# A change to a kernel

A Trainium2 kernel in Tile for eight cores. Each change is traced through the code before it is run; then its result is given, and at the end why.

## The kernel

This version passes the check below. Parts that the changes do not touch are left out, as marked.

~~~python
import ml_dtypes
import numpy as np
import concourse.bass as bass
from concourse import mybir
AF = mybir.ActivationFunctionType
OP = mybir.AluOpType
AX = mybir.AxisListType
F32 = mybir.dt.float32
BF = mybir.dt.bfloat16
FP16 = mybir.dt.float16
I32 = mybir.dt.int32
F32R = mybir.dt.float32r
NPBF = ml_dtypes.bfloat16
N = 3327
T = 26
R = 416
NT = T * 128
HID = 341
GROUPS = [list(range(8))]
QT = [(0, 128), (128, 128), (256, 128), (384, 32)]
HC = [(0, 128), (128, 128), (256, 85)]
# ... lines 22 to 27 stand in the diff
def _tables():
    inv = 1.0 / 10000.0 ** (np.arange(0, 32, 2, dtype=np.float32) / 32)
    fr = np.outer(np.arange(NT, dtype=np.float32), inv)
    emb = np.concatenate([fr, fr], axis=-1)
    cos, sin = np.cos(emb).astype(np.float32), np.sin(emb).astype(np.float32)
# ... lines 33 to 54 left out
class _Blob:
    def __init__(self):
        self.parts, self.off, self.n = [], {}, 0
    def add(self, name, arr):
# ... lines 59 to 63 left out
        self.parts.append(full)
# ... lines 65 to 134 left out
def kernel(tc, ins, outs):
    nc = tc.nc
    out = outs[0]
    V, S, G, TE = nc.vector, nc.scalar, nc.gpsimd, nc.tensor
# ... lines 139 to 143 left out
    sb_cm = tc.tile_pool(name="sb", bufs=1)
    wk_cm = tc.tile_pool(name="wk", bufs=1)
    sb = sb_cm.__enter__()
    wk = wk_cm.__enter__()
    sbp = sb
    pa_cm = tc.tile_pool(name="pa", bufs=1)
    pa = pa_cm.__enter__()
# ... lines 151 to 163 left out
    An = pa1.tile([128, 4, NT], BF, name="An")
# ... lines 165 to 171 left out
    ga = sb.tile([128, 3, 2], BF, name="ga")
    nc.gpsimd.dma_start(ga[:], ins["L0_gnn_gat_a"][:, :, :].rearrange("k (s o) u -> o k (s u)", s=2))
    nc.gpsimd.dma_start(xb[0:127, T - 1, :], ins["x"][3200:N, :])
    adj = ins["adj"]
# ... lines 176 to 189 left out
    wgru, bgru = {}, {}
# ... lines 191 to 200 left out
    lnw = sb.tile([128, 2], BF, name="lnw")
# ... lines 202 to 224 left out
    idb, cenb, bidt, selqt, selut, selkt = (vb[n] for n in ("idb", "cen", "bid", "selq", "selu", "selk"))
    idl = vb["idb2"]
    selet, onesb, s12t = vb["sele"], vb["onesb"], vb["s12"]
    sel96t, nbt, idf = (vf[n] for n in ("sel96", "nb", "idf"))
# ... lines 229 to 231 left out
    AT = pa.tile([128, 432 * T], BF, name="AT")
    MT = pa.tile([128, 432 * T], BF, name="MT")
    ATv = AT[:, : T * R].rearrange("p (t r) -> p t r", r=R)
    MTv = MT[:, : T * R].rearrange("p (t r) -> p t r", r=R)
    ATd = AT[:].rearrange("p (t q) -> p t q", q=432)[:, :, :16]
    MTd = MT[:].rearrange("p (t q) -> p t q", q=432)[:, :, :16]
    hT = sb.tile([128, R], F32, name="hT")
    hThl = sb.tile([128, 2, R], BF, name="hThl")
# ... lines 240 to 243 left out
    uhl = pa.tile([128, T, 35], FP16, name="uhl")
    V.memset(uhl[:], 0.0)
    def split(hl, src, eng_hi):
        if eng_hi is S:
            S.copy(hl[:, 0, :], src)
        else:
            eng_hi.tensor_copy(hl[:, 0, :], src)
        V.tensor_tensor(hl[:, 1, :], src, hl[:, 0, :], OP.subtract)
    ps_cm = tc.tile_pool(name="ps1", bufs=6, space=bass.MemoryType.PSUM)
    ps = ps_cm.__enter__()
    def bank(dt=F32, n=512):
        return ps.tile([128, n], dt, name="b", tag="b")
    bu = ps.tile([128, 512], F32, name="bu", tag="bu", bufs=1)
    be = ps.tile([128, 512], F32, name="be", tag="be", bufs=1)
    st = pa.tile([128, T, 6], F32, name="st")
    mv = pa.tile([128, T, 2], F32, name="mv")
    rs = sb.tile([128, T], F32, name="rs")
    xTa = pa1.tile([128, T, 128], BF, name="xTa")
    def xgroup(t0, t1):
        b = bank(BF, 1024)
        for t in range(t0, t1):
            TE.transpose(b[:, (t - t0) * 128 : (t - t0) * 128 + 128], xb[:, t, :], idb)
        S.copy(xTa[:, t0:t1, :].rearrange("p a b -> p (a b)"), b[:, : (t1 - t0) * 128])
        for t in range(t0, t1):
# ... lines 268 to 275 stand in the diff
    b0 = bank(BF, 1024)
    for k in range(3):
# ... lines 278 to 301 stand in the diff
        eng.tensor_scalar(hn[:, t, :], xb[:, t, :], mv[:, t, 0:1], rs[:, t : t + 1], OP.subtract, OP.mult)
    def hweight(t, eng):
        b = bank()
        TE.matmul(b[:, :384], lhsT=xTa[:, t, :], rhs=rw16[:], start=True, stop=True)
        if eng is S:
            S.activation(hW[:, t, :], b[:, :384], AF.Copy, scale=rs[:, t : t + 1])
        else:
            V.tensor_scalar(hW[:, t, :], b[:, :384], rs[:, t : t + 1], None, OP.mult)
    def ablock(qt):
        r0, rn = QT[qt]
        step = 1024 // rn
        for t0 in range(0, T, step):
            n = min(step, T - t0)
            b = bank(BF, 1024)
            for j in range(n):
                TE.transpose(
                    b[:, j * rn : j * rn + rn], An[:rn, qt, (t0 + j) * 128 : (t0 + j) * 128 + 128], idb[:rn, :rn]
                )
            bv_ = b[:, : n * rn].rearrange("p (t r) -> p t r", r=rn)
            if n < 8:
# ... lines 322 to 328 stand in the diff
        )
    def eblock(qt):
        r0, rn = QT[qt]
        for t in range(T):
            TE.matmul(
                be[:35, r0 : r0 + rn],
                lhsT=uhl[:, t, :],
                rhs=MTv[:, t, r0 : r0 + rn],
# ... lines 337 to 348 stand in the diff
    V.tensor_tensor(mv[:, :, 1], st[:, :, 2], st[:, :, 5], OP.add)
    V.tensor_tensor(dmu[:], dmu[:], dmu[:], OP.mult)
    V.tensor_scalar(mv[:, :, 1], mv[:, :, 1], 1.0 / 128, None, OP.mult)
    V.scalar_tensor_tensor(mv[:, :, 1], dmu[:], 0.25, mv[:, :, 1], OP.mult, OP.add)
    V.tensor_scalar(mv[:, :, 0], mv[:, :, 0], 0.5, None, OP.mult)
    ugroup(0, 26)
# ... lines 355 to 392 stand in the diff
    dmb = dmt.unsqueeze(1).to_broadcast([128, T, 16])
    EG = pa.tile([6, 8, R + 4], FP16, name="EG")
    with tc.collective(replica_groups=GROUPS, shared_outs=[EG[:]], sems=1) as cc:
        (recv,) = cc.sems
        inc = cc.remote_dma_broadcast_einops(EG[0:3], eh[:], remote_sem=recv, repeat="R p f -> S p R f")
        inc += cc.remote_dma_broadcast_einops(EG[3:6], el[:], remote_sem=recv, repeat="R p f -> S p R f")
        cc.wait_inc(recv, inc, acquire=[EG[:]])
    hweight(0, S)
    hweight(1, V)
    S.copy(xTb[:], xTa[:, :, bass.ds(pid * 16, 16)])
    xTbf = xTb[:].rearrange("p a b -> p (a b)")
    bc_ = bank()
    TE.matmul(bc_[:, :R], lhsT=cenb, rhs=xTbf, start=True, stop=True)
    hs = pa.tile([128, R], F32, name="hs")
    S.square(hs[:], bc_[:, :R])
    hweight(2, S)
    hweight(3, V)
    bvx = bank()
    TE.matmul(bvx[:, :R], lhsT=oneso.bitcast(F32R), rhs=hs[:].bitcast(F32R), start=True, stop=True)
    S.activation(hs[:], bvx[:, :R], AF.Ln, bias=eps5[:])
    S.activation(hs[:], hs[:], AF.Exp, scale=-0.5)
    V.tensor_tensor(dgz[:], ATd, dmb, OP.mult)
# ... lines 415 to 422 stand in the diff
    V.tensor_tensor(lw[:, 1:2], lw[:, 1:2], lw[:, 0:1], OP.subtract)
    V.tensor_scalar(lw[:, 1:2], lw[:, 1:2], 1.0 / 31, None, OP.mult)
    bc = bank()
    TE.matmul(bc[:96, 0:2], lhsT=sel96t, rhs=lw[:], start=True, stop=True)
    lw96 = sb.tile([96, 2], F32, name="lw96")
    V.tensor_copy(lw96[:], bc[:96, 0:2])
    negc = sb.tile([96, 1], F32, name="negc")
    V.scalar_tensor_tensor(negc[:], lw96[:, 1:2], nbt, lw96[:, 0:1], OP.mult, OP.subtract)
    EGv = EG[:, :, :R].rearrange("k r (t q) -> k t r q", q=16)
    GA = An[:96, 0, :]
    GT = An[:, 1, : T * 96].rearrange("p (t b) -> p t b", b=96)
    chunks = [(j0, min(512, NT - j0)) for j0 in range(0, NT, 512)]
    def gchunk(j0, n):
        b = bank()
        TE.matmul(b[:96, :n], lhsT=s12t, rhs=EGv[:, j0 // 128 : (j0 + n) // 128], start=True, stop=True)
        ge = pa.tile([96, 512], F32, name="ge", bufs=3)
        V.tensor_scalar(ge[:, :n], b[:96, :n], negc[:], LNCAP, OP.add, OP.min)
        S.activation(GA[:, j0 : j0 + n], ge[:, :n], AF.Exp)
    def gtrans(j0, n):
        t0, m = j0 // 128, n // 128
# ... lines 443 to 467 stand in the diff
    TE.matmul(bo[:96, :R], lhsT=bidt, rhs=ind[:], start=True, stop=True)
    sm = pa.tile([96, R], F32, name="sm")
    V.tensor_scalar(sm[:], bs[:96, :R], 1e-30, None, OP.max)
    pw = pa.tile([96, R], I32, name="pw")
    V.tensor_scalar(pw[:], sm[:].bitcast(I32), 0x7F800000, None, OP.bitwise_and)
    V.tensor_scalar(pw[:], pw[:], -1, 0x7F000000, OP.mult, OP.add)
    oh = pa.tile([96, R], BF, name="oh")
    V.tensor_tensor(oh[:], bo[:96, :R], pw[:].bitcast(F32), OP.mult)
    on1 = pa.tile([96, R], BF, name="on1")
    S.copy(on1[:], bo[:96, :R])
    ohf = pa.tile([96, R], F32, name="ohf")
    V.tensor_tensor(ohf[:], sm[:], pw[:].bitcast(F32), OP.mult)
    S.activation(ohf[:], ohf[:], AF.Ln, scale=3.0)
    S.activation(ohf[:], ohf[:], AF.Exp, scale=-1.0)
    G.tensor_tensor(ohf[:], ohf[:], on1[:], OP.mult)
    ohl = pa.tile([96, 2, R], BF, name="ohl")
# ... lines 484 to 494 stand in the diff
    wT = {}
    for key, t in wgru.items():
        b = bank(BF, 1024)
        for g in range(3):
            TE.transpose(b[:, g * 128 : g * 128 + 128], t[:, g, :], idb)
# ... lines 500 to 517 stand in the diff
    hnf = hn[:].rearrange("p a b -> p (a b)")
    W3 = 3 * R
    def three(ap):
        return ap.rearrange("p (k r) -> p k r", k=3)
    PAb = [three(An[:, 3, i * W3 : i * W3 + W3].bitcast(FP16)) for i in range(2)] + [three(hnf[:, :W3])]
    pcb = [three(xbf[:, i * W3 : i * W3 + W3]) for i in range(2)] + [three(hnf[:, W3 : 2 * W3].bitcast(BF))]
    def mm_hl(dst, w, hl, start, stop):
        TE.matmul(dst, lhsT=w, rhs=hl[:, 0, :], start=start, stop=False)
        TE.matmul(dst, lhsT=w, rhs=hl[:, 1, :], start=False, stop=stop)
    p2_cm = tc.tile_pool(name="ps2", bufs=2, space=bass.MemoryType.PSUM)
    p2 = p2_cm.__enter__()
    es = [p2.tile([128, 512], F32, name=f"es{k}", tag=f"es{k}", bufs=1) for k in range(3)]
    def mbank():
        return p2.tile([128, 512], F32, name="m", tag="m", bufs=1)
# ... lines 532 to 537 left out
    def scale(k):
        b = mbank()
        TE.matmul(b[:, :R], lhsT=selst[:, k, :], rhs=ohl[:, 0, :], start=True, stop=False)
        TE.matmul(b[:, :R], lhsT=selst[:, k, :], rhs=ohl[:, 1, :], start=False, stop=True)
        S.copy(esc[:, k, :], b[:, :R])
    def diag_row():
        b = mbank()
        TE.matmul(b[:, :R], lhsT=onesb, rhs=dg[:].rearrange("p a b -> p (a b)"), start=True, stop=True)
        S.copy(dbc[:], b[:, :R])
    bg = {4: diag_row, 7: lambda: scale(0), 9: lambda: scale(1), 11: lambda: scale(2)}
    ewi, ewh, eb = wT["edge", "ih"], wT["edge", "hh"], gb["edge"]
    def e_hn():
        b = mbank()
        mm_hl(b[:, :R], ewh[:, 256:384], hThl, True, True)
        S.activation(ghb[:], b[:, :R], AF.Identity, scale=0.5, bias=eb[:, 3:4])
    def e_gate(i, dst):
        b = mbank()
        mm_hl(b[:, :R], ewh[:, 128 * i : 128 * i + 128], hThl, True, False)
        mm_hl(b[:, :R], ewi[:, 128 * i : 128 * i + 128], nshl, False, True)
        S.activation(dst[:], b[:, :R], AF.Tanh, scale=0.5, bias=eb[:, i : i + 1])
    def e_n():
        V.scalar_tensor_tensor(ghb[:], gtr[:], 1.0, ghb[:], OP.add, OP.mult)
        b = mbank()
        mm_hl(b[:, :R], ewi[:, 256:384], nshl, True, True)
        V.tensor_tensor(ghb[:], b[:, :R], ghb[:], OP.add)
    bg[13] = e_hn
    bg[15] = lambda: e_gate(0, gtr)
    bg[17] = lambda: e_gate(1, gtz)
    bg[19] = e_n
    bg[20] = lambda: S.activation(gnn[:], ghb[:], AF.Tanh, bias=eb[:, 2:3])
# ... lines 568 to 573 stand in the diff
        at = ATv[:, t, :]
        for k in range(3):
            P = p2.tile([128, 512], F32, name="P", tag="P", bufs=4)
            TE.matmul(
                P[:, :R],
# ... lines 579 to 583 left out
            if k == 2 and t % 8:
                V.tensor_tensor(PA[:, k, :], P[:, :R], at, OP.mult)
            else:
                S.copy(pc[:, k, :], P[:, :R])
                (G if k == 0 else V).tensor_tensor(PA[:, k, :], pc[:, k, :], at, OP.mult)
        PAs[t] = PA
    def gather_es(t):
        for k in (2, 1, 0):
            TE.matmul(
                es[k][:, :R],
                lhsT=hW[:, t, k * 128 : k * 128 + 128],
                rhs=PAs[t][:, k, :],
                start=t == 0,
                stop=t == T - 1,
            )
    products(0)
    products(1)
    for t in range(2, T):
# ... lines 602 to 610 stand in the diff
        V.tensor_tensor(esc[:, k, :], es[k][:, :R], esc[:, k, :], OP.mult)
    V.tensor_tensor(esT[:], esc[:, 0, :], esc[:, 1, :], OP.add)
    V.tensor_tensor(esT[:], esT[:], esc[:, 2, :], OP.add)
    split(eshl, esT[:], S)
    G.tensor_tensor(gnn[:], gnn[:], dbc[:], OP.mult)
    G.tensor_tensor(ed[:], gnn[:], xT[:], OP.add)
    G.tensor_scalar(dh[:], dbc[:], 0.5, None, OP.mult)
# ... lines 618 to 621 left out
    sb2_cm = tc.tile_pool(name="sb2", bufs=1)
    wk2_cm = tc.tile_pool(name="wk2", bufs=1)
    sb = sb2_cm.__enter__()
    wk = wk2_cm.__enter__()
    ps_cm = tc.tile_pool(name="ps3", bufs=8, space=bass.MemoryType.PSUM)
# ... lines 627 to 629 left out
    nhb, ntr, ntz, nnn = (wk.tile([128, R], F32, name=n) for n in ("nhb", "ntr", "ntz", "nnn"))
    wi, wh, bb = wT["node", "ih"], wT["node", "hh"], gb["node"]
    pr, pz, pn, pi = bank3(), bank3(), bank3(), bank3()
    mm_hl(pn[:, :R], wh[:, 256:384], hThl, True, True)
    mm_hl(pr[:, :R], wh[:, 0:128], hThl, True, False)
    mm_hl(pz[:, :R], wh[:, 128:256], hThl, True, False)
    wqT = sb.tile([128, 3, 128], BF, name="wqT")
    b = bank3(BF, 1024)
    for k in range(3):
        TE.transpose(b[:, k * 128 : k * 128 + 128], wqn[:, k, :], idl)
    TE.transpose(b[:, 384:392], rtn[:], idl[:8, :8])
    S.activation(nhb[:], pn[:, :R], AF.Identity, scale=0.5, bias=bb[:, 3:4])
# ... lines 642 to 644 left out
    S.activation(ntr[:], pr[:, :R], AF.Tanh, scale=0.5, bias=bb[:, 0:1])
    V.scalar_tensor_tensor(nhb[:], ntr[:], 1.0, nhb[:], OP.add, OP.mult)
    V.tensor_tensor(nhb[:], pi[:, :R], nhb[:], OP.add)
    S.activation(ntz[:], pz[:, :R], AF.Tanh, scale=0.5, bias=bb[:, 1:2])
    S.activation(nnn[:], nhb[:], AF.Tanh, bias=bb[:, 2:3])
# ... lines 650 to 652 left out
    V.tensor_tensor(ntr[:], hT[:], nnn[:], OP.subtract)
    G.tensor_tensor(tn[:], nnn[:], dbc[:], OP.mult)
# ... lines 655 to 661 left out
    w13T = {w: sb.tile([128, 8, 384], BF, name=w + "T") for w in ("w1", "w3")}
# ... lines 663 to 702 left out
    hh = sb.tile([128, R], F32, name="hh")
# ... lines 704 to 707 left out
    S.activation(r1[:], bv[:, :R], AF.Ln, bias=epst[:, 0:1])
    S.activation(r1[:], r1[:], AF.Exp, scale=-0.5)
# ... lines 710 to 712 left out
    for q, (r0, rn) in enumerate(QT):
        for i in range(2):
            TE.matmul(
                bvv[:rn, q * 64 : q * 64 + 64],
                lhsT=hhl[:, i, r0 : r0 + rn],
# ... lines 718 to 729 left out
    split(khl, k1[:], S)
    ksq = wk.tile([64, R], BF, name="ksq")
    S.square(ksq[:], k1[:])
    kst = sb.tile([97, 2, R + 2], BF, name="kst")
    G.memset(kst[0:96, :, R:], 0.0)
    G.memset(kst[96:97, :, :], 1.0)
    kn = sb.tile([97, 2, 1], F32, name="kn")
    for g in range(2):
# ... lines 738 to 740 left out
        S.copy(kst[0:96, g, :R], b[:96, :R])
        b = bank3()
        TE.matmul(b[:97, :R], lhsT=selut[0:64, g, :], rhs=ksq[:], start=True, stop=True)
        V.tensor_reduce(kn[96:97, g, :], b[96:97, :R], AX.X, OP.max)
    V.tensor_scalar(kst[96:97, :, R : R + 1], kn[96:97], 1.02, None, OP.mult)
    vs = sb.tile([128, 4, 2, 2, 32], BF, name="vs")
    for (pp, q0, q1) in ((128, 0, 3), (32, 3, 4)):
        src = bvv[:pp, q0 * 64 : q1 * 64].rearrange("p (q g d) -> p q g d", g=2, d=32)
        V.tensor_copy(vs[:pp, q0:q1, :, 0, :], src)
        V.tensor_tensor(vs[:pp, q0:q1, :, 1, :], src, vs[:pp, q0:q1, :, 0, :], OP.subtract)
    KR = sb.tile([97, 2, 8, R + 2], BF, name="KR")
# ... lines 752 to 763 stand in the diff
                inc += cc.remote_dma_broadcast_einops(
                    VG[:, q * 8 : q * 8 + rn // 16, g, 0:64],
                    vs[:rn, q, g, :, :].rearrange("p a b -> p (a b)"),
                    remote_sem=recv,
# ... lines 768 to 773 stand in the diff
    q1, q2 = ntr, ntz
    V.tensor_tensor(q1[:], bq[:, :R], cqt[:, 0, :], OP.mult)
    V.tensor_tensor(q2[:], bqr[:, :R], cqt[:, 1, :], OP.mult)
    V.tensor_tensor(q1[:], q1[:], q2[:], OP.add)
    qhl = sb.tile([128, 2, R], BF, name="qhl")
    split(qhl, q1[:], S)
# ... lines 780 to 782 left out
    for h in range(4):
# ... lines 784 to 786 left out
        S.copy(QS[0:96, h, :], b[:96, :R])
# ... lines 788 to 797 left out
    for h in range(4):
        b = bank3()
        TE.matmul(b[:97, :R], lhsT=selut[:, h, :], rhs=qsq[:], start=True, stop=True)
        bqn.append(b)
    V.tensor_reduce(kmx[96:97, :, 0], KR[96:97, :, :, R], AX.X, OP.max)
    V.tensor_scalar(kmx[96:97], kmx[96:97], -1.02 / 260, None, OP.mult)
    sev = sb.tile([97, 1], F32, name="sev")
    G.memset(sev[:], 7.0)
    for h in range(4):
        if h % 2:
            S.activation(QS[96:97, h, :], bqn[h][96:97, :R], AF.Identity, scale=kmx[96:97, h // 2, :], bias=sev[96:97])
        else:
            V.tensor_scalar(QS[96:97, h, :], bqn[h][96:97, :R], kmx[96:97, h // 2, :], 7.0, OP.mult, OP.add)
    for t0, t1 in ((0, 8), (8, 26)):
        for g in range(2):
            dst = KG[:, g, :].rearrange("p (t r q) -> p r t q", r=8, q=16)[:, :, t0:t1]
            V.tensor_copy(dst, KR[:, g, :, :R].rearrange("p r (t q) -> p r t q", q=16)[:, :, t0:t1])
# ... lines 815 to 821 stand in the diff
    def row_max():
        p4_cm = tc.tile_pool(name="ps4", bufs=1, space=bass.MemoryType.PSUM)
        p4 = p4_cm.__enter__()
        mxt = sb.tile([128, 1024], BF, name="mxt")
        nc.sync.dma_start(mxt[:], const("mx_c", mx)[bass.ds(pid, 1)].rearrange("o p n -> (o p) n"))
        mxs = sb.tile([128, 4, 4, 4], F32, name="mxs")
        V.memset(mxs[:], -3e38)
        for h in range(4):
            for q, (r0, rn) in enumerate(QT):
                ntile = 8 * q + (8 if q < 3 else 2)
                for ch in range(q + 1):
                    k0 = ch * 1024
                    kn_ = min(1024, ntile * 128 - k0)
                    b = p4.tile([128, 2, 512], F32, name="sx", tag="sx", bufs=1)
                    for i in range((kn_ + 511) // 512):
                        w = min(512, kn_ - i * 512)
                        diag = ch == q
                        TE.matmul(
                            b[:rn, i, :w],
                            lhsT=QS[0:96, h, r0 : r0 + rn],
# ... lines 842 to 845 left out
                        if diag:
                            TE.matmul(
                                b[:rn, i, :w],
                                lhsT=idb[:rn, :rn],
                                rhs=mxt[:rn, i * 512 : i * 512 + w],
# ... lines 851 to 853 left out
                    src = b[:rn, :, :] if kn_ == 1024 else b[:rn, 0, :kn_]
                    V.tensor_reduce(mxs[:rn, h, q, ch : ch + 1], src, AX.XY if kn_ == 1024 else AX.X, OP.max)
        mxr = sb.tile([128, 4, 4], F32, name="mxr")
        V.tensor_reduce(mxr[:], mxs[:], AX.X, OP.max)
        bt = p4.tile([128, 512], F32, name="bt", tag="bt", bufs=1)
        for q, (r0, rn) in enumerate(QT):
            TE.transpose(bt[:4, r0 : r0 + rn], mxr[:rn, :, q], idf[:rn, :rn])
        mrow = sb.tile([4, R], F32, name="mrow")
        S.copy(mrow[:], bt[:4, :R])
        for h in range(4):
            b = p4.tile([128, 512], F32, name="bt2", tag="bt2", bufs=1)
            TE.matmul(b[:, :R], lhsT=selmt[:, h, :], rhs=mrow[:], start=True, stop=True)
            S.copy(QS[96:97, h, :], b[96:97, :R])
        p4_cm.__exit__(None, None, None)
    def attend(nm, exact):
        p5_cm = tc.tile_pool(name="ps5" + nm, bufs=1, space=bass.MemoryType.PSUM)
        p5 = p5_cm.__enter__()
        def score(dst, t, h, w):
            c0 = 16 * t
# ... lines 873 to 877 left out
        def value(t, h, p):
            TE.matmul(po[h][:, 16 * t : R], lhsT=VG[:, t, h // 2, :], rhs=p, start=t == 0, stop=t == T - 1)
        work = []
        t = 0
        while t < T:
# ... lines 883 to 886 left out
            elif w > 128:
                work.append((256, w, [(t, h) for h in range(4)]))
                t += 1
            else:
                work.append((128, w, [(tt, h) for tt in (t, t + 1) for h in range(4)]))
                t += 2
        def scores(un):
            st_, w, lst = un
            s = p5.tile([128, 1024], F32, name="sa", tag="sa", bufs=2)
            sv = s[:].rearrange("p (a b) -> p a b", b=st_)
            pr = wk.tile([128, 1024], BF, name="pr", bufs=4)
            pv = pr[:].rearrange("p (a b) -> p a b", b=st_)
            for i, (tt, h) in enumerate(lst):
                score(sv[:, i, :w], tt, h, w)
            S.activation(pv[:, :, :w], sv[:, :, :w], AF.Exp)
            if not exact:
                nt = 1 if lst[0][0] == lst[-1][0] else 2
                m = len(lst) // nt
                for i in range(nt):
                    o = w - (R - 16 * lst[i * m][0])
                    V.tensor_tensor(
                        pv[:, i * m : i * m + m, o : o + 16],
                        pv[:, i * m : i * m + m, o : o + 16],
                        cmk.unsqueeze(1).to_broadcast([128, m, 16]),
# ... lines 911 to 913 left out
        def values(un, pv):
            st_, w, lst = un
            for i, (tt, h) in enumerate(lst):
                value(tt, h, pv[:, i, w - (R - 16 * tt) : w])
        hist = []
        for un in work:
            hist.append((un, scores(un)))
            if len(hist) > 2:
                values(*hist.pop(0))
# ... lines 923 to 962 stand in the diff
    def b6(dt=F32, n=512):
        return p6.tile([128, n], dt, name="d", tag="d", bufs=6)
    ba = b6()
    TE.matmul(ba[:, :R], lhsT=wo2[:, 0, :], rhs=ohi[:, 0, :], start=True, stop=False)
    TE.matmul(ba[:, :R], lhsT=wo2[:, 1, :], rhs=ohi[:, 1, :], start=False, stop=False)
    TE.matmul(ba[:, :R], lhsT=woT, rhs=olo[:], start=False, stop=True)
    x2 = sb.tile([128, R], F32, name="x2")
    V.tensor_tensor(x2[:], y[:], ba[:, :R], OP.add)
    sq2 = wk.tile([128, R], F32, name="sq2")
# ... lines 972 to 974 left out
    r2 = wk.tile([128, R], F32, name="r2")
    S.activation(r2[:], bv2[:, :R], AF.Ln, bias=epst[:, 1:2])
    S.activation(r2[:], r2[:], AF.Exp, scale=-0.5)
    fl = sb.tile([128, R], F32, name="fl")
    V.scalar_tensor_tensor(fl[:], x2[:], lnwf[:, 1:2], r2[:], OP.mult, OP.mult)
    flhl = sb.tile([128, 2, R], BF, name="flhl")
    split(flhl, fl[:], S)
    flb = flhl[:, 0, :]
    bl = b6()
    for q, (r0, rn) in enumerate(QT):
        for i in range(2):
            TE.matmul(
                bl[:rn, q * 8 : q * 8 + 8], lhsT=flhl[:, i, r0 : r0 + rn], rhs=rtT[:], start=i == 0, stop=i == 1
            )
    G.tensor_tensor(x1[:], x2[:], x1[:], OP.add)
    VGf = VG[:].rearrange("p a b c -> p (a b c)")
    KRf = KR[:].rearrange("p a b c -> p (a b c)")
    a1s = {}
    up = []
    def first_half(e, c):
# ... lines 995 to 997 left out
        up.append((e, c, h1))
    def silu():
# ... lines 1000 to 1002 left out
        a1 = KRf[:, e * R : e * R + R] if c == 2 else VGf[:, i * R : i * R + R]
        S.activation(a1[:hn_, :], h1[:hn_, :R], AF.Silu)
        a1s[e, c] = a1
# ... lines 1006 to 1012 left out
    V.tensor_reduce(m1[:, :, 0], L[:], AX.X, OP.max)
    Lm = sb.tile([128, 4, 8], F32, name="Lm")
    V.tensor_tensor(Lm[:], L[:], m1[:].to_broadcast([128, 4, 8]), OP.subtract)
    E8 = sb.tile([128, 4, 8], F32, name="E8")
    S.activation(E8[:], Lm[:], AF.Exp)
# ... lines 1018 to 1024 left out
    V.scalar_tensor_tensor(c1[:], Lm[:], 0.0, i8t, OP.is_ge, OP.mult)
    V.tensor_reduce(m1[:, :, 0], c1[:], AX.X, OP.max)
    V.tensor_tensor(c1[:], c1[:], m1[:].to_broadcast([128, 4, 8]), OP.is_ge)
    eq = sb.tile([128, 4, 8], F32, name="eq")
    V.scalar_tensor_tensor(eq[:], c1[:], -1e30, Lm[:], OP.mult, OP.add)
    V.tensor_reduce(m1[:, :, 0], eq[:], AX.X, OP.max)
    c2 = sb.tile([128, 4, 8], F32, name="c2")
    V.tensor_tensor(c2[:], eq[:], m1[:].to_broadcast([128, 4, 8]), OP.is_ge)
    V.tensor_tensor(c2[:], c2[:], i8t, OP.mult)
    V.tensor_reduce(m1[:, :, 0], c2[:], AX.X, OP.max)
    V.tensor_tensor(c2[:], c2[:], m1[:].to_broadcast([128, 4, 8]), OP.is_ge)
    V.tensor_tensor(eq[:], c1[:], c2[:], OP.add)
    V.tensor_reduce(Z[:, :, 0], E8[:], AX.X, OP.add)
    V.tensor_tensor(E8[:], E8[:], eq[:], OP.mult)
    s2 = sb.tile([128, 4, 1], F32, name="s2")
    V.tensor_reduce(s2[:, :, 0], E8[:], AX.X, OP.add)
    V.scalar_tensor_tensor(Z[:], Z[:], 1e-9, s2[:], OP.mult, OP.add)
    V.reciprocal(Z[:], Z[:])
    E16 = sb.tile([128, 4, 8], FP16, name="E16")
    V.tensor_tensor(E16[:], E8[:], Z[:].to_broadcast([128, 4, 8]), OP.mult)
    idh = sb.tile([128, 128], FP16, name="idh")
    G.tensor_copy(idh[:], idl)
    bw = b6(FP16, 1024)
    for q, (r0, rn) in enumerate(QT):
        TE.transpose(bw[:8, r0 : r0 + rn], E16[:rn, q, :], idh[:rn, :rn])
    wr = sb.tile([8, R], FP16, name="wr")
    V.tensor_copy(wr[:], bw[:8, :R])
    acc = p6.tile([128, 512], F32, name="acc", tag="acc", bufs=1)
    pend = []
    def flush():
        a2, e, c, hn_ = pend.pop(0)
# ... lines 1056 to 1066 stand in the diff
            if ahead:
                first_half(*ahead.pop(0))
# ... lines 1069 to 1075 stand in the diff
            else:
                V.tensor_tensor(a2[:hn_, :], h3[:hn_, :R], a1s[e, c][:hn_, :], OP.mult)
            pend.append((a2, e, c, hn_))
            if len(pend) > 2:
                flush()
    while pend:
        flush()
    xo_ = sb.tile([128, R], BF, name="xo_")
    V.tensor_tensor(xo_[:], x1[:], acc[:, :R], OP.add)
    bf_ = b6(BF, 1024)
    for q, (r0, rn) in enumerate(QT):
        TE.transpose(bf_[:rn, q * 128 : q * 128 + 128], xo_[:, r0 : r0 + rn], idl)
# ... lines 1088 to 1090 left out
    OG = VGf[:, :NT].rearrange("p (t c) -> p t c", c=128)
    with tc.collective(replica_groups=GROUPS, shared_outs=[OG], sems=1) as cc:
        (recv,) = cc.sems
        inc = 0
        for q, (r0, rn) in enumerate(QT):
            inc += cc.remote_dma_broadcast_einops(
                OG[:, q * 8 : q * 8 + rn // 16, :],
                of[:rn, q, :],
                remote_sem=recv,
                repeat="R (t rr) c -> S (R rr) t c",
                sizes=dict(rr=16),
            )
        cc.wait_inc(recv, inc, acquire=[OG])
    p6_cm.__exit__(None, None, None)
    nc.sync.dma_start(out[0:3200, :].rearrange("(t p) c -> p t c", p=128), OG[:, :25, :])
    nc.scalar.dma_start(out[3200:N, :], OG[0:127, 25, :])
# ... lines 1107 to 1110 left out
~~~

## The check

Each version is built for the chip and then run in the instruction-level simulator with its race detector on. The run must end, and the outputs must be finite and agree with the reference within bounds. A version can fail by a data race, a semaphore race, a deadlock, NaN or inf, wrong values, a read of memory that it has not written, or a refusal by the build. The simulator fills memory that was never written with NaN and refuses most reads of bytes that still belong to an earlier tile. Tile gives a tile its slot at its first write; tiles of one tag take their slots in the order in which the code first writes them, while other ready work may be reordered; a deadlock over slots is found when the kernel is built.

## Change 1, to the kernel above

~~~diff
--- before.py
+++ after.py
@@ -22,6 +22,8 @@
 CAPV = float(2 ** 20)
 LN2 = float(np.log(2.0))
 LNCAP = float(np.log(CAPV))
+BIG = 6e4
+SPACE = 74.0
 THR = CAPV * (1 - 2.0 ** -10)
 def input_shard_spec():
     return {}
@@ -268,8 +270,8 @@
             V.bn_stats(st[:, t, :], xb[:, t, :])
     def ugroup(t0, t1):
         for t in range(t0, t1):
-            TE.matmul(bu[:, t * 3 : t * 3 + 3], lhsT=xTa[:, t, :], rhs=rwh[:], start=True, stop=False)
-            TE.matmul(bu[:, t * 3 : t * 3 + 3], lhsT=xTa[:, t, :], rhs=rwl[:], start=False, stop=True)
+            TE.matmul(bu[:, t * 6 : t * 6 + 6], lhsT=xTa[:, t, :], rhs=rwh[:], start=True, stop=False)
+            TE.matmul(bu[:, t * 6 : t * 6 + 6], lhsT=xTa[:, t, :], rhs=rwl[:], start=False, stop=True)
     xgroup(0, 6)
     xgroup(6, 12)
     gwT = pa.tile([128, 3, 128], BF, name="gwT")
@@ -278,24 +280,25 @@
         TE.transpose(b0[:, k * 128 : k * 128 + 128], gw[:, k, :], idb)
     V.tensor_copy(gwT[:].rearrange("p a b -> p (a b)"), b0[:, :384])
     rw16 = pa.tile([128, 384], FP16, name="rw16")
-    rwh = pa.tile([128, 3], BF, name="rwh")
-    rwl = pa.tile([128, 3], BF, name="rwl")
+    rwh = pa.tile([128, 6], BF, name="rwh")
+    rwl = pa.tile([128, 6], BF, name="rwl")
     b2 = bank()
     b3 = bank()
     TE.matmul(b2[:, :384], lhsT=cenb, rhs=gw[:].rearrange("p a b -> p (a b)"), start=True, stop=True)
-    S.copy(rw16[:], b2[:, :384])
-    xgroup(12, 19)
     b1 = bank()
     for k in range(3):
-        TE.matmul(b1[:, k : k + 1], lhsT=gwT[:, k, :], rhs=ga[:, k, 0:1], start=True, stop=True)
-    rw3 = pa.tile([128, 3], F32, name="rw3")
-    V.tensor_copy(rw3[:], b1[:, 0:3])
-    rw2 = pa.tile([128, 9], BF, name="rw2")
-    V.tensor_copy(rw2[:, 0:3], rw3[:])
-    rwr = pa.tile([128, 3], F32, name="rwr")
-    V.tensor_tensor(rwr[:], rw3[:], rw2[:, 0:3], OP.subtract)
-    V.tensor_copy(rw2[:, 3:6], rwr[:])
-    V.tensor_tensor(rw2[:, 6:9], rwr[:], rw2[:, 3:6], OP.subtract)
+        for i in range(2):
+            c = 3 * i + k
+            TE.matmul(b1[:, c : c + 1], lhsT=gwT[:, k, :], rhs=ga[:, k, i : i + 1], start=True, stop=True)
+    S.copy(rw16[:], b2[:, :384])
+    rw3 = pa.tile([128, 6], F32, name="rw3")
+    V.tensor_copy(rw3[:], b1[:, 0:6])
+    rw2 = pa.tile([128, 18], BF, name="rw2")
+    V.tensor_copy(rw2[:, 0:6], rw3[:])
+    rwr = pa.tile([128, 6], F32, name="rwr")
+    V.tensor_tensor(rwr[:], rw3[:], rw2[:, 0:6], OP.subtract)
+    V.tensor_copy(rw2[:, 6:12], rwr[:])
+    V.tensor_tensor(rw2[:, 12:18], rwr[:], rw2[:, 6:12], OP.subtract)
     hn = pa1.tile([128, T, 128], FP16, name="hn")
     hW = pa.tile([128, T, 384], FP16, name="hW")
     def hnat(eng, t):
@@ -322,7 +325,7 @@
                 V.tensor_copy(ATv[:, t0 : t0 + n, r0 : r0 + rn], bv_)
             else:
                 S.copy(ATv[:, t0 : t0 + n, r0 : r0 + rn], bv_)
-            V.tensor_scalar(MTv[:, t0 : t0 + n, r0 : r0 + rn], bv_, 0.0, None, OP.is_gt)
+            V.tensor_scalar(MTv[:, t0 : t0 + n, r0 : r0 + rn], bv_, 0.0, None, OP.not_equal)
         d0, d1 = 8 * qt, min(T, 8 * qt + 8)
         V.tensor_tensor(
             MTd[:, d0:d1, :], MTd[:, d0:d1, :], dmt.unsqueeze(1).to_broadcast([128, d1 - d0, 16]), OP.mult
@@ -337,12 +340,12 @@
                 start=t == 0,
                 stop=t == T - 1,
             )
+    xgroup(12, 19)
+    for i in range(3):
+        TE.matmul(b3[:, 0:6], lhsT=cenb, rhs=rw2[:, 6 * i : 6 * i + 6], start=i == 0, stop=i == 2)
+    V.tensor_copy(rwh[:], b3[:, 0:6])
+    V.tensor_tensor(rwl[:], b3[:, 0:6], rwh[:], OP.subtract)
     xgroup(19, 26)
-    ablock(0)
-    for i in range(3):
-        TE.matmul(b3[:, 0:3], lhsT=cenb, rhs=rw2[:, 3 * i : 3 * i + 3], start=i == 0, stop=i == 2)
-    V.tensor_copy(rwh[:], b3[:, 0:3])
-    V.tensor_tensor(rwl[:], b3[:, 0:3], rwh[:], OP.subtract)
     dmu = pa.tile([128, T], F32, name="dmu")
     V.tensor_tensor(mv[:, :, 0], st[:, :, 1], st[:, :, 4], OP.add)
     V.tensor_tensor(dmu[:], st[:, :, 1], st[:, :, 4], OP.subtract)
@@ -355,38 +358,39 @@
     S.activation(rs[:], mv[:, :, 1], AF.Ln, bias=eps5[:])
     S.activation(rs[:], rs[:], AF.Exp, scale=-0.5)
     u = pa.tile([128, T, 3], F32, name="u")
-    def uprep():
-        V.tensor_tensor(
-            u[:],
-            bu[:, : 3 * T].rearrange("p (t k) -> p t k", k=3),
-            rs[:].unsqueeze(2).to_broadcast([128, T, 3]),
-            OP.mult,
-        )
-        V.tensor_copy(uhl[:, :, 0:3], u[:])
-        V.tensor_tensor(uhl[:, :, 32:35], u[:], uhl[:, :, 0:3], OP.subtract)
-    uprep()
-    for t in range(20, 26):
+    u2 = pa.tile([128, T, 3], F32, name="u2")
+    buv = bu[:, : 6 * T].rearrange("p (t k) -> p t k", k=6)
+    rsb = rs[:].unsqueeze(2).to_broadcast([128, T, 3])
+    V.tensor_tensor(u[:], buv[:, :, 0:3], rsb, OP.mult)
+    V.tensor_scalar(uhl[:, :, 0:3], u[:], BIG, -BIG, OP.min, OP.max)
+    V.tensor_tensor(uhl[:, :, 32:35], u[:], uhl[:, :, 0:3], OP.subtract)
+    for t in range(9, 26):
         hnat(G, t)
+    ablock(0)
     ablock(3)
+    for t in range(4):
+        hnat(V, t)
     ablock(1)
     eblock(0)
     eblock(3)
+    for t in range(4, 9):
+        hnat(V, t)
     ablock(2)
     eblock(1)
     eblock(2)
     e3 = pa.tile([3, R], F32, name="e3")
     S.copy(e3[:], be[32:35, :R])
-    V.tensor_tensor(e3[:], be[0:3, :R], e3[:], OP.add)
+    V.scalar_tensor_tensor(e3[:], be[0:3, :R], -4 * BIG, e3[:], OP.max, OP.add)
     eo = pa.tile([3, R], F32, name="eo")
     V.scalar_tensor_tensor(eo[:], e3[:], 0.2, e3[:], OP.mult, OP.max)
     eh = pa.tile([3, R + 4], FP16, name="eh")
     el = pa.tile([3, R + 4], FP16, name="el")
     G.memset(eh[:, R:], 0.0)
     G.memset(el[:, R:], 0.0)
-    V.tensor_copy(eh[:, :R], eo[:])
-    V.tensor_tensor(el[:, :R], eo[:], eh[:, :R], OP.subtract)
-    V.tensor_reduce(eh[:, R : R + 1], eo[:], AX.X, OP.max)
-    V.tensor_reduce(eh[:, R + 1 : R + 2], eo[:], AX.X, OP.min)
+    V.tensor_scalar(eh[:, :R], eo[:], BIG, None, OP.min)
+    V.scalar_tensor_tensor(el[:, :R], eo[:], BIG, eh[:, :R], OP.min, OP.subtract)
+    V.tensor_reduce(eh[:, R : R + 1], eh[:, :R], AX.X, OP.max)
+    V.tensor_reduce(eh[:, R + 1 : R + 2], eh[:, :R], AX.X, OP.min)
     xTb = pa.tile([128, T, 16], BF, name="xTb")
     dg = pa.tile([128, T, 16], BF, name="dg")
     dgz = pa.tile([128, T, 16], BF, name="dgz")
@@ -415,8 +419,23 @@
     V.tensor_tensor(dg[:], ATd, dgz[:], OP.subtract)
     V.tensor_copy(ATd, dgz[:])
     V.tensor_tensor(hT[:], bc_[:, :R], hs[:], OP.mult)
-    for t in range(4, 8):
+    split(hThl, hT[:], V)
+    for t in range(4, 12):
         hweight(t, S if t % 2 else V)
+    V.tensor_tensor(u2[:], buv[:, :, 3:6], rsb, OP.mult)
+    bn = bank()
+    for t in range(T):
+        TE.matmul(bn[:, :R], lhsT=hn[:, t, :], rhs=ATv[:, t, :], start=t == 0, stop=t == T - 1)
+    gb = {}
+    for g in ("edge", "node"):
+        t = sb.tile([128, 4], F32, name="gb" + g)
+        G.tensor_tensor(t[:, 0:2], bgru[g, "ih"][:, 0:2], bgru[g, "hh"][:, 0:2], OP.add)
+        G.tensor_scalar(t[:, 0:2], t[:, 0:2], 0.5, None, OP.mult)
+        G.tensor_copy(t[:, 2:3], bgru[g, "ih"][:, 2:3])
+        G.tensor_scalar(t[:, 3:4], bgru[g, "hh"][:, 2:3], 0.5, None, OP.mult)
+        gb[g] = t
+    lnwf = sb.tile([128, 2], F32, name="lnwf")
+    G.tensor_copy(lnwf[:], lnw[:])
     lw = sb.tile([3, 2], F32, name="lw")
     V.tensor_reduce(lw[:, 1:2], EG[0:3, :, R], AX.X, OP.max)
     V.tensor_reduce(lw[:, 0:1], EG[0:3, :, R + 1], AX.X, OP.min)
@@ -443,25 +462,21 @@
         b = bank(BF, 1024)
         for t in range(m):
             TE.transpose(b[:, t * 96 : t * 96 + 96], GA[:, (t0 + t) * 128 : (t0 + t) * 128 + 128], idb[:96, :96])
-        V.tensor_copy(An[:, 1, t0 * 96 : (t0 + m) * 96], b[:, : m * 96])
-    nh = 8
+        S.copy(An[:, 1, t0 * 96 : (t0 + m) * 96], b[:, : m * 96])
+    nh = 12
+    bs = be
+    def sums(j0, n):
+        for t in range(j0 // 128, (j0 + n) // 128):
+            TE.matmul(bs[:96, :R], lhsT=GT[:, t, :], rhs=MTv[:, t, :], start=t == 0, stop=t == T - 1)
     for i, (j0, n) in enumerate(chunks):
         gchunk(j0, n)
-        if i % 2 == 0:
-            hweight(nh, S)
-            nh += 1
+        if i >= 1:
+            gtrans(*chunks[i - 1])
         if i >= 2:
-            gtrans(*chunks[i - 2])
-    gtrans(*chunks[5])
+            sums(*chunks[i - 2])
     gtrans(*chunks[6])
-    bs = be
-    for t in range(T):
-        TE.matmul(bs[:96, :R], lhsT=GT[:, t, :], rhs=MTv[:, t, :], start=t == 0, stop=t == T - 1)
-    for t in range(20):
-        hnat(G if t % 4 == 3 else V, t)
-    while nh < 20:
-        hweight(nh, S if nh % 2 else V)
-        nh += 1
+    sums(*chunks[5])
+    sums(*chunks[6])
     ind = pa.tile([96, R], BF, name="ind")
     V.tensor_scalar(ind[:], bs[:96, :R], THR, None, OP.is_lt)
     bo = bank()
@@ -484,11 +499,8 @@
     G.tensor_copy(ohl[:, 0, :], ohf[:])
     G.tensor_tensor(ohl[:, 1, :], ohf[:], ohl[:, 0, :], OP.subtract)
     while nh < T:
-        hweight(nh, S)
+        hweight(nh, S if nh % 2 else V)
         nh += 1
-    bn = bank()
-    for t in range(T):
-        TE.matmul(bn[:, :R], lhsT=hn[:, t, :], rhs=ATv[:, t, :], start=t == 0, stop=t == T - 1)
     nshl = pa.tile([128, 2, R], BF, name="nshl")
     S.preload_act_table_set("exp_and_others")
     split(nshl, bn[:, :R], S)
@@ -500,18 +512,7 @@
         w = sb.tile([128, 384], BF, name="wT" + key[0] + key[1])
         S.copy(w[:], b[:, :384])
         wT[key] = w
-    split(hThl, hT[:], G)
     G.tensor_copy(xT[:], xTbf)
-    gb = {}
-    for g in ("edge", "node"):
-        t = sb.tile([128, 4], F32, name="gb" + g)
-        G.tensor_tensor(t[:, 0:2], bgru[g, "ih"][:, 0:2], bgru[g, "hh"][:, 0:2], OP.add)
-        G.tensor_scalar(t[:, 0:2], t[:, 0:2], 0.5, None, OP.mult)
-        G.tensor_copy(t[:, 2:3], bgru[g, "ih"][:, 2:3])
-        G.tensor_scalar(t[:, 3:4], bgru[g, "hh"][:, 2:3], 0.5, None, OP.mult)
-        gb[g] = t
-    lnwf = sb.tile([128, 2], F32, name="lnwf")
-    G.tensor_copy(lnwf[:], lnw[:])
     esc = An[:, 2, : 6 * R].bitcast(F32).rearrange("p (k r) -> p k r", k=3)
     ps_cm.__exit__(None, None, None)
     xbf = xb[:].rearrange("p a b -> p (a b)")
@@ -568,6 +569,46 @@
     bg[21] = lambda: V.tensor_tensor(gtr[:], hT[:], gnn[:], OP.subtract)
     bg[22] = lambda: V.scalar_tensor_tensor(gtz[:], gtz[:], 1.0, gtr[:], OP.add, OP.mult)
     bg[23] = lambda: V.scalar_tensor_tensor(gnn[:], gtz[:], 0.5, gnn[:], OP.mult, OP.add)
+    nacc = hnf[:, 2 * W3 :].bitcast(BF)
+    nind = sbp.tile([128, 3], F32, name="nind")
+    nib = sbp.tile([128, 1], BF, name="nib")
+    fs = sbp.tile([3, 32], FP16, name="fs")
+    FS = sbp.tile([3, 8, 32], FP16, name="FS")
+    fc = sbp.tile([3, 2], F32, name="fc")
+    fcb = sbp.tile([3, 1], BF, name="fcb")
+    slowf = sbp.tile([128, 1], I32, name="slowf")
+    def pair(i):
+        return AT[:, 2 * R * i : 2 * R * i + 2 * R]
+    def fold(i):
+        V.tensor_tensor(nacc, nacc if i > 1 else pair(0), pair(i), OP.min)
+    def local_flag():
+        V.tensor_scalar(nacc, nacc, 0.0, None, OP.is_lt, OP.max, accum_out=nind[:, 0:1])
+        uf = u[:].rearrange("p a b -> p (a b)")
+        for i, sg in ((1, 1.0), (2, -1.0)):
+            V.tensor_scalar(nacc[:, : 3 * T], uf, sg, None, OP.mult, OP.max, accum_out=nind[:, i : i + 1])
+        for i in (1, 2):
+            V.scalar_tensor_tensor(nind[:, 0:1], nind[:, i : i + 1], BIG, nind[:, 0:1], OP.is_ge, OP.max)
+        V.tensor_copy(nib[:], nind[:, 0:1])
+        b = mbank()
+        TE.matmul(b[:, 0:1], lhsT=onesb, rhs=nib[:], start=True, stop=True)
+        V.tensor_copy(fs[:, 0:1], b[0:3, 0:1])
+    def send_flag():
+        with tc.collective(replica_groups=GROUPS, shared_outs=[FS[:]], sems=1) as cc:
+            (recv,) = cc.sems
+            inc = cc.remote_dma_broadcast_einops(FS[:], fs[:], remote_sem=recv, repeat="R p f -> S p R f")
+            cc.wait_inc(recv, inc, acquire=[FS[:]])
+    def range_flag():
+        V.tensor_tensor(fc[:, 0:1], lw[:, 0:1], lw[:, 0:1], OP.mult)
+        V.tensor_scalar(fc[:, 0:1], fc[:, 0:1], 46000.0**2, None, OP.is_gt)
+        V.scalar_tensor_tensor(fc[:, 0:1], lw[:, 1:2], SPACE, fc[:, 0:1], OP.is_gt, OP.max)
+    def global_flag():
+        V.tensor_reduce(fc[:, 1:2], FS[:, :, 0], AX.X, OP.max)
+        V.tensor_tensor(fcb[:], fc[:, 0:1], fc[:, 1:2], OP.add)
+        b = mbank()
+        TE.matmul(b[:, 0:1], lhsT=onesb[0:3, :], rhs=fcb[:], start=True, stop=True)
+        V.tensor_scalar(slowf[:], b[:, 0:1], 0.0, None, OP.is_gt)
+    checks = {t: (lambda t=t: fold(t - 1)) for t in range(2, 14)}
+    checks.update({14: local_flag, 16: send_flag, 18: range_flag, 24: global_flag})
     PAs = {}
     def products(t):
         PA, pc = PAb[t % 3], pcb[t % 3]
@@ -602,9 +643,104 @@
         products(t)
         if t in bg:
             bg[t]()
+        if t in checks:
+            checks[t]()
         gather_es(t - 2)
     gather_es(T - 2)
     gather_es(T - 1)
+    def general():
+        f32 = lambda ap: ap.bitcast(F32)
+        urow = f32(hnf)[0:T, 0:768].rearrange("p (s c) -> p s c", s=6)
+        acc = f32(hnf)[:, 768 : 768 + 8 * T].rearrange("p (t c) -> p t c", c=8)
+        offd = hnf[:, 2048:2176].bitcast(BF)
+        V.tensor_scalar(offd, idl, -1.0, 1.0, OP.mult, OP.add)
+        ud = tc.dram_tile([6, NT], F32, name="ud")
+        for i in range(6):
+            b = mbank()
+            TE.transpose(b[:T, :128], (u2 if i > 2 else u)[:, :, i % 3], idf)
+            V.tensor_copy(urow[:, i, :], b[:T, :128])
+            nc.sync.dma_start(ud[i, :].rearrange("(t p) -> t p", p=128), urow[:, i, :])
+        UB = [f32(An[:, 2 * i : 2 * i + 2, :].rearrange("p a b -> p (a b)")) for i in range(2)]
+        row = xTa[:].rearrange("p a b -> p (a b)")
+        junk = f32(xbf)
+        V.memset(row, 0.0)
+        for k in range(3):
+            for i in range(2):
+                nc.sync.dma_start(UB[i], ud[3 * i + k, :].partition_broadcast(128))
+            for t in range(T):
+                n = min(128, N - 128 * t)
+                if n < 128:
+                    V.memset(row, 0.0)
+                nc.sync.dma_start(row[:n, :N], adj[128 * t : 128 * t + n, :])
+                blk = row[:, 128 * t : 128 * t + 128]
+                V.tensor_tensor(blk, blk, offd, OP.mult)
+                for hf in range(2):
+                    c0 = 1664 * hf
+                    for i in range(2):
+                        for sg in range(2):
+                            c = 4 * hf + 2 * i + sg
+                            V.scalar_tensor_tensor(
+                                junk,
+                                row[:, c0 : c0 + 1664],
+                                0.0,
+                                UB[i][:, c0 : c0 + 1664],
+                                OP.is_lt if sg else OP.is_gt,
+                                OP.mult,
+                                accum_out=acc[:, t, c : c + 1],
+                            )
+            V.tensor_tensor(acc[:, :, 0:4], acc[:, :, 0:4], acc[:, :, 4:8], OP.add)
+            V.tensor_tensor(acc[:, :, 4], acc[:, :, 0], acc[:, :, 3], OP.add)
+            V.tensor_tensor(acc[:, :, 5], acc[:, :, 1], acc[:, :, 2], OP.add)
+            V.scalar_tensor_tensor(st[:, :, k], acc[:, :, 4], 0.2, acc[:, :, 4], OP.mult, OP.max)
+            V.scalar_tensor_tensor(st[:, :, 3 + k], acc[:, :, 5], 0.2, acc[:, :, 5], OP.mult, OP.max)
+        a1, a2, mx_, mxb = (f32(xbf)[:, R * i : R * i + R] for i in range(4))
+        den = f32(An[:, 0, :])[:, 0:R]
+        mr = f32(An[:, 0, :])[:, R : R + 4]
+        mrow = f32(An[:, 0, :])[0:1, 2 * R : 3 * R]
+        w = An[:, 1, 0:R].bitcast(FP16)
+        onef = f32(An[:, 0, :])[:, 3 * R : 3 * R + 128]
+        V.memset(onef, 1.0)
+        def logits(t, k):
+            at = ATv[:, t, :]
+            V.tensor_scalar(a1, at, 0.0, st[:, t, k : k + 1], OP.is_gt, OP.mult)
+            V.tensor_scalar(a2, at, 0.0, st[:, t, 3 + k : 4 + k], OP.is_lt, OP.mult)
+            V.tensor_tensor(a1, a1, a2, OP.add)
+            V.tensor_scalar(a2, at, 0.0, -9e15, OP.is_equal, OP.mult)
+            V.tensor_tensor(a1, a1, a2, OP.add)
+        for k in range(3):
+            V.memset(mx_, -3e38)
+            V.memset(den, 0.0)
+            for t in range(T):
+                logits(t, k)
+                V.tensor_tensor(mx_, mx_, a1, OP.max)
+            for q, (r0, rn) in enumerate(QT):
+                b = mbank()
+                TE.transpose(b[:rn, :128], mx_[:, r0 : r0 + rn], idf)
+                V.tensor_reduce(mr[:rn, q : q + 1], b[:rn, :128], AX.X, OP.max)
+            b = mbank()
+            for q, (r0, rn) in enumerate(QT):
+                TE.transpose(b[:1, r0 : r0 + rn], mr[:rn, q : q + 1], idf[:rn, :rn])
+            V.tensor_copy(mrow, b[:1, :R])
+            b = mbank()
+            TE.matmul(b[:, :R], lhsT=onef[0:1, :], rhs=mrow, start=True, stop=True)
+            V.tensor_copy(mxb, b[:, :R])
+            for t in range(T):
+                logits(t, k)
+                V.tensor_tensor(a1, a1, mxb, OP.subtract)
+                V.tensor_scalar(a1, a1, -100.0, None, OP.max)
+                S.activation(a2, a1, AF.Exp)
+                V.tensor_tensor(den, den, a2, OP.add)
+                V.tensor_tensor(w, a2, ATv[:, t, :], OP.mult)
+                TE.matmul(
+                    es[k][:, :R], lhsT=hW[:, t, k * 128 : k * 128 + 128], rhs=w, start=t == 0, stop=t == T - 1
+                )
+            b = mbank()
+            TE.matmul(b[:, :R], lhsT=onef, rhs=den, start=True, stop=True)
+            V.tensor_scalar(a1, b[:, :R], 3.0, None, OP.mult)
+            V.reciprocal(esc[:, k, :], a1)
+    sv_ = nc.values_load(slowf[0:1, 0:1], min_val=0, max_val=1)
+    with tc.If(sv_ > 0):
+        general()
     esT = sbp.tile([128, R], F32, name="esT")
     eshl = sbp.tile([128, 2, R], BF, name="eshl")
     for k in range(3):
@@ -752,12 +888,9 @@
     KG = sb.tile([97, 2, NT], BF, name="KG")
     VG = sb.tile([128, T, 2, 128], BF, name="VG")
     G.memset(VG[:, :, :, 64:128], 1.0)
-    with tc.collective(replica_groups=GROUPS, shared_outs=[KR[:]], sems=1) as cc:
-        (recv,) = cc.sems
-        inc = cc.remote_dma_broadcast_einops(KR[:], kst[:], remote_sem=recv, repeat="R p k f -> S p k R f")
-        cc.wait_inc(recv, inc, acquire=[KR[:]])
-    with tc.collective(replica_groups=GROUPS, shared_outs=[VG[:]], sems=1) as cc:
-        (recv,) = cc.sems
+    with tc.collective(replica_groups=GROUPS, shared_outs=[KR[:], VG[:]], sems=2) as cc:
+        recvk, recv = cc.sems
+        inck = cc.remote_dma_broadcast_einops(KR[:], kst[:], remote_sem=recvk, repeat="R p k f -> S p k R f")
         inc = 0
         for q, (r0, rn) in enumerate(QT):
             for g in range(2):
@@ -768,6 +901,7 @@
                     repeat="R (t rr) c -> S (R rr) t c",
                     sizes=dict(rr=16),
                 )
+        cc.wait_inc(recvk, inck, acquire=[KR[:]])
         cc.wait_inc(recv, inc, acquire=[VG[:]])
     y = sb.tile([128, R], F32, name="y")
     V.tensor_tensor(y[:], xc[:, :R], r1[:], OP.mult)
@@ -815,7 +949,7 @@
     ps_cm.__exit__(None, None, None)
     ohi = sb.tile([128, 2, R], BF, name="ohi")
     olo = sb.tile([128, R], BF, name="olo")
-    dmin = sb.tile([128, 4, 1], F32, name="dmin")
+    dmin = sb.tile([128, 4, 2], F32, name="dmin")
     flag = sb.tile([128, 1], I32, name="flag")
     lgb = sb.tile([128, 1], F32, name="lgb")
     V.memset(lgb[:], LN2 * (127 - 0.043))
@@ -923,40 +1057,43 @@
         while hist:
             values(*hist.pop(0))
         p5_cm.__exit__(None, None, None)
-    def smallest(po):
+    def normalise(nm):
+        rcs = []
         for h in range(4):
-            V.tensor_reduce(dmin[64:65, h, :], po[h][64:65, :R], AX.X, OP.min)
-        V.tensor_reduce(dmin[64:65, 0, :], dmin[64:65, :, 0], AX.X, OP.min)
-        V.tensor_scalar(flag[64:65], dmin[64:65, 0, :], 1e-30, None, OP.is_lt)
+            rc = wk.tile([128, R], F32, name="rc", bufs=4)
+            den = po[h][64:128, :R]
+            S.activation(rc[0:64, :], den.bitcast(I32), AF.Exp, scale=-LN2 * 2.0**-23, bias=lgb[0:64], accum_out=dmin[0:64, h, 0:1])
+            S.activation(rc[64:128, :], den.bitcast(I32), AF.Exp, scale=-LN2 * 2.0**-23, bias=lgb[64:128])
+            rcs.append(rc)
+        V.tensor_reduce(dmin[0:1, 0, 1:2], dmin[0:1, :, 0], AX.X, OP.add)
+        V.tensor_scalar(flag[0:1], dmin[0:1, 0, 1:2], 1e30, None, OP.is_gt)
+        ons = []
+        for h in range(4):
+            rc = rcs[h]
+            o = 64 * (h % 2)
+            V.tensor_tensor(rc[:], po[h][:, :R], rc[:], OP.mult)
+            tq = wk.tile([64, R], F32, name="tq", bufs=2)
+            V.scalar_tensor_tensor(tq[:], rc[64:128, :], 3.0, rc[64:128, :], OP.subtract, OP.mult)
+            on = wk.tile([128, R], F32, name="on", bufs=3)
+            V.scalar_tensor_tensor(on[o : o + 64, :], tq[:], 3.0, rc[0:64, :], OP.add, OP.mult)
+            ons.append(on)
+            if h < 3:
+                S.copy(ohi[o : o + 64, h // 2, :], on[o : o + 64, :])
+            else:
+                V.tensor_copy(ohi[o : o + 64, h // 2, :], on[o : o + 64, :])
+            (V if h > 1 else G).tensor_tensor(
+                olo[32 * h : 32 * h + 32, :], on[o : o + 32, :], ohi[o : o + 32, h // 2, :], OP.subtract
+            )
     pv_cm = tc.tile_pool(name="psv", bufs=1, space=bass.MemoryType.PSUM)
     pvp = pv_cm.__enter__()
     po = [pvp.tile([128, 512], F32, name=f"po{h}", tag=f"po{h}", bufs=1) for h in range(4)]
     attend("a", False)
-    smallest(po)
-    rcs = []
-    rv = nc.values_load(flag[64:65, 0:1], min_val=0, max_val=1)
+    normalise("a")
+    rv = nc.values_load(flag[0:1, 0:1], min_val=0, max_val=1)
     with tc.If(rv > 0):
         row_max()
         attend("b", True)
-    for h in range(4):
-        rc = wk.tile([128, R], F32, name="rc", bufs=4)
-        den = po[h][64:128, :R]
-        S.activation(rc[0:64, :], den.bitcast(I32), AF.Exp, scale=-LN2 * 2.0**-23, bias=lgb[0:64])
-        S.activation(rc[64:128, :], den.bitcast(I32), AF.Exp, scale=-LN2 * 2.0**-23, bias=lgb[64:128])
-        rcs.append(rc)
-    ons = []
-    for h in range(4):
-        rc = rcs[h]
-        V.tensor_tensor(rc[:], po[h][:, :R], rc[:], OP.mult)
-        tq = wk.tile([64, R], F32, name="tq", bufs=2)
-        V.scalar_tensor_tensor(tq[:], rc[64:128, :], 3.0, rc[64:128, :], OP.subtract, OP.mult)
-        on = wk.tile([128, R], F32, name="on", bufs=2)
-        o = 64 * (h % 2)
-        V.scalar_tensor_tensor(on[o : o + 64, :], tq[:], 3.0, rc[0:64, :], OP.add, OP.mult)
-        S.copy(ohi[o : o + 64, h // 2, :], on[o : o + 64, :])
-        (G if h < 3 else V).tensor_tensor(
-            olo[32 * h : 32 * h + 32, :], on[o : o + 32, :], ohi[o : o + 32, h // 2, :], OP.subtract
-        )
+        normalise("b")
     pv_cm.__exit__(None, None, None)
     p6_cm = tc.tile_pool(name="ps6", bufs=1, space=bass.MemoryType.PSUM)
     p6 = p6_cm.__enter__()
@@ -1056,11 +1193,18 @@
         TE.matmul(
             acc[:, :R], lhsT=w2T[:hn_, e, c, :], rhs=a2[:hn_, :], start=(e == 0 and c == 0), stop=(e == 7 and c == 2)
         )
-    for e in range(8):
+    flws = []
+    def weigh(e):
         bwb = p6.tile([128, 512], F32, name="bwb", tag="bwb", bufs=1)
         TE.matmul(bwb[:, :R], lhsT=selet[:, e, :], rhs=wr[:], start=True, stop=True)
-        flw = wk.tile([128, R], BF, name="flw", bufs=2)
+        flw = wk.tile([128, R], BF, name="flw", bufs=3)
         V.tensor_tensor(flw[:], bwb[:, :R], flb, OP.mult)
+        flws.append(flw)
+    weigh(0)
+    for e in range(8):
+        if e < 7:
+            weigh(e + 1)
+        flw = flws[e]
         for c, (h0, hn_) in enumerate(HC):
             h3 = b6()
             TE.matmul(h3[:hn_, :R], lhsT=w13T["w3"][:, e, h0 : h0 + hn_], rhs=flw[:], start=True, stop=True)
@@ -1069,7 +1213,7 @@
             if up:
                 silu()
             a2 = wk.tile([128, R], BF, name="a2", bufs=4)
-            if c == 2 and 1 < e < 7:
+            if c == 2 and 3 < e < 7:
                 h3b = wk.tile([128, R], BF, name="h3b", bufs=2)
                 S.copy(h3b[:hn_, :], h3[:hn_, :R])
                 G.tensor_tensor(a2[:hn_, :], h3b[:hn_, :], a1s[e, c][:hn_, :], OP.mult)
~~~

### Trace

1. Hunks in order.
- Constants BIG and SPACE.
- `bu` stride goes 3 to 6 per tile. `rwh`, `rwl`, `rw3`, `rw2`, `rwr` are widened, and the `b1` columns use both halves of `ga`.
- The mask op becomes `not_equal`.
- `xgroup(12, 19)` and the `b3` matmuls move later. `u2` and clamps are added, and `hnat`/`ablock` are reordered.
- `eh`/`el` are clamped. `split(hThl)`, the `gb` code and the `bn` matmuls move earlier.
- `gtrans` copies on Scalar, and `sums` is chunked into `bs`.
- New tiles `nind`, `nib`, `fs`, `FS`, `fc`, `fcb`, `slowf`, with checks run in the product loop and one new collective.
- New `general()` under `tc.If`.
- The KR and VG collectives merge with two semaphores.
- `normalise` is called twice, the second time under `tc.If`. `dmin` gains a column, and `on` and `flw` get 3 slots.

2. Widened weights. Six columns times 26 tiles is 156 fp32, inside the 512 of one bank. `b1` columns are `c = 3 * i + k`: 0, 1, 2 for i=0 and 3, 4, 5 for i=1. `rw2` is filled at 0:6, 6:12 and 12:18, and the `b3` loop reads `6 * i : 6 * i + 6`, that is 0, 6 and 12. Every column read is written. `ga` is [128, 3, 2], so `i : i + 1` is in range.

3. Does `ugroup(0, 26)` read `rwh` before its write? The copy `V.tensor_copy(rwh[:], b3[:, 0:6])` now stands before `xgroup(19, 26)`, and `ugroup` follows. The order is right.

4. Slots of tag "b": six, plus `bu` and `be`, makes 8 banks. `b3` takes its slot at its first matmul, now after the `xgroup(12, 19)` bank in code order. `bn` holds one slot from its matmuls until `split(nshl, bn[:, :R], S)`. Meanwhile `gchunk`, `gtrans`, `hweight` and `bo` take short-lived ones from the other five, each freed by its own reads. No cycle of waits forms.

5. `hn` for `bn`: the calls cover 9..25 on G, 0..3 on V and 4..8 on V, so all 26 tiles are written. `hW`: 0..3, then 4..11, then `nh = 12` up to 25, so none is missed.

6. Chunked sums. There are seven chunks: six of 512 and one of 256. At i=1, `gtrans` takes chunk 0. At i=2, `gtrans` takes chunk 1 and `sums` chunk 0. At i=6, they take chunks 5 and 4. Afterwards come `gtrans(6)`, `sums(5)` and `sums(6)`. Start falls at t=0 and stop at t=25, in the bank of `be`. The earlier reads of `be` into `e3` precede under that same tile, so the first sum is ordered behind them.

7. Clamps. 6e4 is below the FP16 maximum. `scalar_tensor_tensor(e3[:], be[0:3, :R], -4 * BIG, e3[:], ...)` has one PSUM input and one SBUF input, which satisfies the limit of one PSUM tensor input on VectorE. The padding of `eh` and `el` is still zeroed by `G.memset(eh[:, R:], 0.0)` and its twin before they are broadcast whole.

8. Flag folding. `nacc` is hnf from 2496 to 3328, 832 wide, equal to `2 * R`. `pair(i)` runs to 13 * 832 = 10816 = T * R. Checks t=2..13 call `fold(1)`..`fold(12)`. Trip 1 reads `pair(0)` and `pair(1)`, trip 7 reads `nacc` and `pair(7)`, trip 12 ends at 10816. PAb[2] and pcb[2] occupy 0..2496, so there is no overlap. `nind` column 0 is written at t=14, and columns 1 and 2 in the following loop, before the `is_ge` reads.

9. Flag message. `fs = sbp.tile([3, 32], FP16, name="fs")`. Its only writer is `V.tensor_copy(fs[:, 0:1], b[0:3, 0:1])`, one column of 32. At t=16 `send_flag` issues `remote_dma_broadcast_einops(FS[:], fs[:], remote_sem=recv, ...)`, whose source is all 32 columns. Who writes `fs[:, 1:32]`? The name is introduced by this diff, and no added line memsets it. The left-out lines are unchanged and precede this name or do not know it. Columns 1..31 on three partitions, 62 bytes each, are therefore read unwritten.

10. Is the read harmless because only `FS[:, :, 0]` is consumed by `tensor_reduce`? That restricts the use at the receivers, not the source read: the DMA moves the whole 64-byte rows. The check names a read of memory never written as a failure by itself. The other padded messages are filled fully: the padding of `kst` by `G.memset(kst[0:96, :, R:], 0.0)` and `G.memset(kst[96:97, :, :], 1.0)`, and `eh`, `el` as in step 7. The send lies on the unconditional path, executed on every core whatever the flag says.

11. `general()`. `urow` takes f32 columns 0..768, `acc` 768..976 and `offd` fp16 2048..2176, all disjoint. Each `UB[i]` is 6656 bf16, which is 3328 fp32. `junk` has 1664, matching each half row. `w` is FP16 against FP16 `hW`. PSUM stays at three `es`, one `m` and four `P`. The dtype of `adj` is in left-out lines, so the cast rule for the sync queue cannot be decided here. `tc.dram_tile` has no printed definition.

12. Merged collective: `recvk` and `recv` are waited on separately, each with its own `inc`, and KR and VG are acquired apart. This holds together.

13. `normalise`: `accum_out=dmin[0:64, h, 0:1]` for h=0..3 precedes the `dmin[0:1, :, 0]` reduction, and column 1 of h=0 is written before the `is_gt`. Four `rc` tiles fill four slots. The fourth `on` waits for the first one's copy and subtract, both already issued in code. `weigh(e + 1)` keeps two `flw` live out of three.

14. Weighing. Arithmetic, banks and semaphores close. The one fault found is certain on every schedule: the broadcast at t=16 reads 31 unwritten columns of `fs`, before the `general` branch and attention. Forecast: the simulator stops on a read of unwritten SBUF there. The remaining doubt is whether bytes merely carried by a DMA and never used count.

Verdict before the run: it reads memory that it has not written, or goes out of bounds (chance of passing: 14 in 100).

### Result

The version read memory that it had not written, or went out of bounds.

~~~text
concourse.bass_interp.WorkerFailure: Worker process crashed during simulation: 3 (exit code 1)
Worker 3 raised RuntimeError: Attempt to read data for sbuf tensor fs_970 (id: 95) accessed memory that's partially uninitialized
~~~

## Why change 1 failed

Another version passed the same check. Against the failing version:

~~~diff
--- before.py
+++ after.py
@@ -23,7 +23,7 @@
 LN2 = float(np.log(2.0))
 LNCAP = float(np.log(CAPV))
 BIG = 6e4
-SPACE = 74.0
+SPACE = -1.0
 THR = CAPV * (1 - 2.0 ** -10)
 def input_shard_spec():
     return {}
@@ -591,7 +591,7 @@
         V.tensor_copy(nib[:], nind[:, 0:1])
         b = mbank()
         TE.matmul(b[:, 0:1], lhsT=onesb, rhs=nib[:], start=True, stop=True)
-        V.tensor_copy(fs[:, 0:1], b[0:3, 0:1])
+        V.tensor_copy(fs[:], b[0:3, 0:1].to_broadcast([3, 32]))
     def send_flag():
         with tc.collective(replica_groups=GROUPS, shared_outs=[FS[:]], sems=1) as cc:
             (recv,) = cc.sems
~~~

The added tile `fs = sbp.tile([3, 32], FP16, name="fs")` has one writer, `V.tensor_copy(fs[:, 0:1], b[0:3, 0:1])`. That fills 1 of 32 columns, 2 of the 64 bytes on each of three partitions. At t=16 `send_flag` pushes the whole tile with `remote_dma_broadcast_einops(FS[:], fs[:], ...)`, so the send reads 31 unwritten columns, 62 bytes per partition. The simulator tracks written bytes and stops there: the message names `fs_970` as "partially uninitialized". The deciding rule is the check's own, restated by the message: a read of unwritten memory by a `repeat=` broadcast fails, even where the bytes are only carried.

The second hunk cures it: `V.tensor_copy(fs[:], b[0:3, 0:1].to_broadcast([3, 32]))` writes all 32 columns before the send. The other hunk changes `SPACE` only; `range_flag` compares `lw[:, 1:2]` with it, and it touches no byte of `fs`.

A chip would very likely be unharmed by this read (not run): the DMA would carry stale bytes into columns 1 to 31 of `FS`, and the only printed consumer is `V.tensor_reduce(fc[:, 1:2], FS[:, :, 0], AX.X, OP.max)`, which takes column 0.

The trace in hindsight. The forecast was right. Step 9 decided it: one written column against a 32-column source, 62 unwritten bytes per partition, recounted and correct; step 10 rightly refused to excuse the read because only column 0 is used. The result settles the doubt left in step 14: bytes merely carried by a DMA do count. Step 5 (`hn` from 9..25, 0..3, 4..8), step 6 (seven chunks) and step 8 (`nacc` 832 wide, last pair ending at 10816) recount correctly. Step 1 is false in one point: the diff moves the `b3` matmuls earlier, from after `xgroup(19, 26)` and `ablock(0)` to before both, not later; the verdict does not rest on it. Step 11 left the dtype of `adj` open because of left-out lines, and `tc.dram_tile` because its definition is not printed. The trace named no second fault.

To carry over. When a change adds a small padded message tile for a `repeat=` broadcast, compare the columns its writers fill with the whole source of the send; the simulator refuses unwritten padding there even if receivers use only one column.
